# A change to a kernel

A Trainium2 kernel in Tile for eight cores. Each change is traced through the code before it is run; then its result is given, and at the end why.

## The inputs

From the reference program:

~~~python
kernel_name = 'mk_prb_d1_jaxref_r4_0c5936'
_drawn_inputs = setup_float32
def setup_float32(seed: int=0):
    np.random.seed(seed)
    _w = jnp.asarray
    def _L0_attn_setup():
        import jax, jax.numpy as jnp
        import numpy as np
        HIDDEN = 512
        KEY = 512
        EPS = 1e-05
        key = jax.random.key(0)
        k1, k2, k3 = jax.random.split(key, 3)
        B, S = (4, 512)
        x = jax.random.normal(k1, (B, S, HIDDEN), dtype=jnp.float32)
        bq = 1.0 / np.sqrt(HIDDEN)
        qkv = jax.random.uniform(k2, (HIDDEN, KEY * 3), minval=-bq, maxval=bq, dtype=jnp.float32)
        bo = 1.0 / np.sqrt(KEY)
        o_proj = jax.random.uniform(k3, (KEY, HIDDEN), minval=-bo, maxval=bo, dtype=jnp.float32)
        gamma = jnp.ones((HIDDEN,), dtype=jnp.float32)
        beta = jnp.zeros((HIDDEN,), dtype=jnp.float32)
        return {'x': x, 'qkv': qkv, 'o_proj': o_proj, 'gamma': gamma, 'beta': beta}
    _L0_attn_in = _L0_attn_setup()
    def _L0_ffn_setup():
        import jax, jax.numpy as jnp
        import numpy as np
        def _sparsify_2to4(h):
            B, S, I = h.shape
            g = h.reshape(B, S, I // 4, 4)
            a = jnp.abs(g)
            _, idx = jax.lax.top_k(a, 2)
            pos = jnp.arange(4)
            mask = (pos == idx[..., 0:1]) | (pos == idx[..., 1:2])
            return (g * mask.astype(g.dtype)).reshape(B, S, I)
        key = jax.random.key(0)
        k1, k2, k3, k4 = jax.random.split(key, 4)
        B, S, H, I = (4, 512, 512, 2048)
        x = jax.random.normal(k1, (B, S, H), dtype=jnp.float32)
        w_gate = jax.random.normal(k2, (H, I), dtype=jnp.float32) / np.sqrt(H)
        w_up = jax.random.normal(k3, (H, I), dtype=jnp.float32) / np.sqrt(H)
        w_down = jax.random.normal(k4, (I, H), dtype=jnp.float32) / np.sqrt(I)
        return {'x': x, 'w_gate': w_gate, 'w_up': w_up, 'w_down': w_down}
    _L0_ffn_in = _L0_ffn_setup()
    _d = {'L0_attn_x': _L0_attn_in['x'], 'L0_attn_qkv': _L0_attn_in['qkv'], 'L0_attn_o_proj': _L0_attn_in['o_proj'], 'L0_attn_gamma': _L0_attn_in['gamma'], 'L0_attn_beta': _L0_attn_in['beta'], 'L0_ffn_w_gate': _L0_ffn_in['w_gate'], 'L0_ffn_w_up': _L0_ffn_in['w_up'], 'L0_ffn_w_down': _L0_ffn_in['w_down']}
    _x0 = _d['L0_attn_x']
    _d['L0_attn_x'] = jax.random.normal(jax.random.fold_in(jax.random.key(0), 1), (1, 2048, 512), dtype=_x0.dtype)
    del _x0
    return _d
def setup_float32(seed=0):
    import zlib
    import numpy as np
    out = dict(_drawn_inputs(seed))
    spreads = {'L0_attn_gamma': (1.0, 0.6), 'L0_attn_beta': (0.0, 0.526)}
    factors = {'L0_attn_qkv': 3.124, 'L0_attn_o_proj': 2.993}
    for name, (base, spread) in spreads.items():
        noise = np.random.default_rng([zlib.crc32(name.encode()), seed]).standard_normal(out[name].shape)
        drawn = base * np.exp(spread * noise) if base else spread * noise
        out[name] = jnp.asarray(drawn.astype(out[name].dtype))
    for name, factor in factors.items():
        out[name] = (out[name] * factor).astype(out[name].dtype)
    return out
def setup_inputs():
    return {k: jnp.asarray(v).astype(jnp.bfloat16) for k, v in setup_float32(0).items()}
~~~

## The kernel

This version passes the check below.

~~~python
from concourse import mybir
import concourse.bass as bass
from concourse.libnrt import PhysicalAddress
from concourse.replica_groups import get_dma_mask_from_physical, logical_to_physical_core_id
F32 = mybir.dt.float32
BF16 = mybir.dt.bfloat16
I32 = mybir.dt.int32
ALU = mybir.AluOpType
ACTF = mybir.ActivationFunctionType
ENG = mybir.EngineType
AX = mybir.AxisListType
C = 8
R = 256
H = 512
KC = H // 128
NB = 16
ENGINES = 8
EPS = 1e-5
NEG = -1e30
SCALE = 1.0 / (512.0 ** 0.5)
BANKS = [[0], [1], [2], [3, 5], [4, 6, 7]]
PIECES = [[(0, 256), (256, 512)], [(0, 256), (256, 448), (448, 512)]]
def input_shard_spec():
    return {"L0_attn_o_proj": (None, "hbm")}
def kernel(tc, ins, outs):
    nc = tc.nc
    x = ins["L0_attn_x"].rearrange("a (r c) h -> (a c) r h", c=C)
    qkv, wo = ins["L0_attn_qkv"], ins["L0_attn_o_proj"]
    gam, bet = ins["L0_attn_gamma"], ins["L0_attn_beta"]
    w_gate, w_up, w_down = ins["L0_ffn_w_gate"], ins["L0_ffn_w_up"], ins["L0_ffn_w_down"]
    out = outs[0].rearrange("a (t r c) h -> (a t) r c h", t=2, c=C)
    with (
        tc.sbuf_pool(name="once", bufs=1) as P,
        tc.sbuf_pool(name="work", bufs=2) as W,
        tc.psum_pool(name="ps", bufs=5) as PS,
        tc.psum_pool(name="pf", bufs=3) as PF,
    ):
        walls = [P.tile([128, C, 256], BF16, name=n) for n in ("wall_a", "wall_v")]
        zT_all = [
            P.tile([128, C, 16, KC, 8], BF16, name="zT_all0"),
            P.tile([128, C, KC, 128], BF16, name="zT_all1"),
        ]
        z_all = [P.tile([128, 8, H], BF16, name=f"z_all{t}") for t in range(2)]
        o_tiles = [[P.tile([128, C, 256], BF16, name=f"o_all{t}{n}") for n in range(2)] for t in range(2)]
        rows = P.tile([128, 2, H], BF16, name="rows")
        gb = P.tile([128, 128], BF16, name="gb")
        wg = [P.tile([128, KC, 512], BF16, name=f"wg{g}") for g in range(4)]
        wu = [P.tile([128, KC, 512], BF16, name=f"wu{g}") for g in range(4)]
        wd = [P.tile([128, 4, H], BF16, name=f"wd{g}") for g in range(4)]
        def load_w(eng, tiles, w, g, k0=0, k1=KC):
            return eng.dma_start(
                out=tiles[g][:, k0:k1, :],
                in_=w[k0 * 128:k1 * 128, g * 512:(g + 1) * 512].rearrange("(k p) i -> p k i", p=128),
            )
        xt = P.tile([128, 2, H], BF16, name="xt")
        wqv = P.tile([128, 2, 512], BF16, name="wqv")
        wk = P.tile([128, 2, 512], BF16, name="wk")
        wos = P.tile([128, KC, 256], BF16, name="wos")
        def load_gu(g):
            return load_w(nc.sync, wg, w_gate, g), load_w(nc.sync, wu, w_up, g)
        def load_d(g):
            return nc.sync.dma_start(out=wd[g][:], in_=w_down[g * 512:(g + 1) * 512, :].rearrange("(p e) h -> p e h", e=4))
        def hold(inst, producer, why):
            tc.add_manual_dep(
                inst.ins, producer.ins.name,
                mybir.DependencyInfo(mybir.DependencyClass.Sync, mybir.DependencyReason.DATA), reason=why,
            )
        groups = [list(range(C))]
        with (
            tc.collective(
                replica_groups=groups,
                shared_outs=[v[:] for v in walls + zT_all + z_all] + [v[:] for w in o_tiles for v in w],
                sems=7 + len(PIECES[0]) + len(PIECES[1]),
            ) as cc,
            tc.manual_schedule(engines={ENG.PE, ENG.SP, ENG.Pool, ENG.DVE, ENG.Activation}),
        ):
            for arm in tc.SwitchCoreId([ENG.SP], n=128):
                me = arm.logical % C
                hb, half = me // 2, me % 2
                for t in range(2):
                    nc.sync.dma_start(out=xt[:, t, :], in_=x[me, t * 128:(t + 1) * 128, :])
                nc.sync.dma_start(out=wqv[:, 0, :], in_=qkv[hb * 128:(hb + 1) * 128, 0:512])
                for a in range(2):
                    lo = half * 256 + a * 128
                    nc.sync.dma_start(out=wk[:, a, :], in_=qkv[lo:lo + 128, 512:1024])
                    load_w(nc.sync, wg, w_gate, 0, 2 * a, 2 * a + 2)
                nc.sync.dma_start(out=wqv[:, 1, :], in_=qkv[hb * 128:(hb + 1) * 128, 1024:1536])
            load_w(nc.sync, wu, w_up, 0)
            nc.gpsimd.memset(gb[:], 0.0)
            for i, v in enumerate((gam, bet)):
                nc.sync.dma_start(out=gb[4 * i:4 * i + 4, :], in_=v.rearrange("(k p) -> k p", k=KC))
            for i, v in enumerate((gam, bet)):
                nc.sync.dma_start(out=rows[:, i, :], in_=v.rearrange("(a h) -> a h", a=1).broadcast_to([128, H]))
            nc.sync.dma_start(
                out=wos[:],
                in_=wo.rearrange("(k p) o -> p k o", p=128),
            )
            load_w(nc.sync, wg, w_gate, 1)
            load_w(nc.sync, wu, w_up, 1)
            V, G = nc.vector, nc.gpsimd
            sent, o_sems = cc.sems[6], iter(cc.sems[7:])
            iw = P.tile([128, 128], F32, name="iw")
            ip = P.tile([128, 1], I32, name="ip")
            nc.gpsimd.iota(iw[:], pattern=[[1, 128]], base=0, channel_multiplier=0, allow_small_or_imprecise_dtypes=True)
            nc.gpsimd.iota(ip[:], pattern=[[0, 1]], base=0, channel_multiplier=1)
            ipa = P.tile([128, 1], I32, name="ipa")
            ipb = P.tile([128, 1], I32, name="ipb")
            ipf = P.tile([128, 1], F32, name="ipf")
            key = P.tile([128, 1], F32, name="key")
            keyb = P.tile([128, 1], F32, name="keyb")
            onesq = P.tile([128, 128], BF16, name="onesq")
            V.memset(onesq[:], 1.0)
            ramp = P.tile([128, 512], BF16, name="ramp")
            V.memset(ramp[:], 0.0)
            epsb = P.tile([128, 2], F32, name="epsb")
            V.memset(epsb[:, 0:1], EPS)
            V.memset(epsb[:, 1:2], EPS * EPS)
            ident = P.tile([128, 128], BF16, name="ident")
            V.tensor_copy(out=ipf[:], in_=ip[:])
            V.tensor_scalar(out=ident[:], in0=iw[:], scalar1=ipf[:], scalar2=None, op0=ALU.is_equal)
            V.tensor_scalar(out=ipa[:], in0=ip[:], scalar1=15, scalar2=3, op0=ALU.bitwise_and, op1=ALU.logical_shift_left)
            V.tensor_scalar(out=ipb[:], in0=ip[:], scalar1=4, scalar2=None, op0=ALU.logical_shift_right)
            G.tensor_copy(out=key[:], in_=ipa[:])
            G.tensor_copy(out=keyb[:], in_=ipb[:])
            G.tensor_tensor(out=key[:], in0=key[:], in1=keyb[:], op=ALU.add)
            mask8 = P.tile([128, 16, 8], BF16, name="mask8")
            G.tensor_scalar(
                out=mask8[:].rearrange("p t c -> p (t c)"), in0=iw[:], scalar1=key[:], scalar2=NEG, op0=ALU.is_lt, op1=ALU.mult
            )
            pidg = nc.gpsimd.partition_id()
            mask = P.tile([128, 2, 32], BF16, name="mask")
            nc.gpsimd.memset(mask[:, 0, 16:32], 0.0)
            nc.gpsimd.memset(mask[:, 1, 0:16], NEG)
            for j in range(2):
                nc.gpsimd.tensor_copy(
                    out=mask[:, j, 16 * j:16 * j + 16], in_=mask8[:, :, bass.ds(pidg, 1)].rearrange("p t c -> p (t c)")
                )
            stats = P.tile([128, 3, 6], F32, name="stats")
            mv = P.tile([128, 2, 2], F32, name="mv")
            sd = P.tile([128, 2], F32, name="sd")
            rs = P.tile([128, 4, 2], F32, name="rs")
            ratio = P.tile([128, 2], BF16, name="ratio")
            nmr = P.tile([128, 2], F32, name="nmr")
            y = P.tile([128, 2, H], BF16, name="y")
            xn = P.tile([128, 2, H], BF16, name="xn")
            resid = P.tile([128, 2, H], F32, name="resid")
            mean, var = mv[:, :, 0], mv[:, :, 1]
            def rstd(t, i, j):
                V.bn_aggr(out=mv[:, t, :], in_=stats[:, i:j, :])
                nc.scalar.activation(out=sd[:, t:t + 1], in_=var[:, t:t + 1], func=ACTF.Sqrt, bias=epsb[:, 0:1])
            def normalise(t):
                V.reciprocal(out=rs[:, 0, t:t + 1], in_=sd[:, t:t + 1])
                V.tensor_scalar(
                    out=xn[:, t, :], in0=xt[:, t, :], scalar1=mean[:, t:t + 1], scalar2=rs[:, 0, t:t + 1],
                    op0=ALU.subtract, op1=ALU.mult,
                )
            V.bn_stats(out=stats[:, 0, :], in_=xt[:, 0, :])
            rstd(0, 0, 1)
            V.bn_stats(out=stats[:, 1, :], in_=xt[:, 1, 0:256])
            normalise(0)
            V.bn_stats(out=stats[:, 2, :], in_=xt[:, 1, 256:512])
            def transpose4(src, evac, pool=PF, tag="pf"):
                ps = pool.tile([128, KC, 128], BF16, name=tag, tag=tag)
                for k in range(KC):
                    nc.tensor.transpose(ps[:, k, :], src(k), ident[:])
                evac(ps)
            wT = P.tile([128, 4, KC, 128], BF16, name="wT")
            def wt(i, src, evac):
                transpose4(lambda k: src[:, k * 128:(k + 1) * 128], lambda ps: evac(out=wT[:, i, :, :], in_=ps[:]), PS, "sc")
            idle = PS.tile([128, 512], F32, name="sc", tag="sc")
            for _ in range(6):
                nc.tensor.matmul(idle[:], onesq[:], ramp[:], start=True, stop=True)
            xnT = P.tile([128, KC, R], BF16, name="xnT")
            zT = [P.tile([128, 16, KC, 8], BF16, name="zT0"), P.tile([128, KC, 128], BF16, name="zT1")]
            zT_rows = [zT[0][:].rearrange("p r k b -> p k b r"), zT[1][:]]
            xqT = P.tile([128, KC, R], BF16, name="xqT")
            def rows_T(t, n):
                def evac(ps):
                    for k in range(0, KC, n):
                        V.tensor_copy(out=xnT[:, k:k + n, t * 128:(t + 1) * 128], in_=ps[:, k:k + n, :])
                transpose4(lambda k: xn[:, t, k * 128:(k + 1) * 128], evac)
            wt(0, wqv[:, 0, :], nc.scalar.copy)
            rstd(1, 1, 3)
            wt(1, wk[:, 0, :], nc.scalar.copy)
            nc.tensor.matmul(idle[:, 0:256], onesq[:], ramp[:, 0:256], start=True, stop=True)
            rows_T(0, 2)
            wt(2, wk[:, 1, :], nc.scalar.copy)
            normalise(1)
            nc.scalar.activation(out=rs[:, 2, :], in_=var, func=ACTF.Sqrt, bias=epsb[:, 1:2], scale=1.0 + EPS)
            warm = P.tile([128, 1], F32, name="warm")
            nc.scalar.activation(out=warm[:], in_=epsb[:, 0:1], func=ACTF.Silu)
            pa = PS.tile([128, 256], F32, name="sc", tag="sc")
            def query_slice():
                for a in range(2):
                    for k in range(KC):
                        nc.tensor.matmul(pa[:, a * 128:(a + 1) * 128], wT[:, 0, k, :], wT[:, 1 + a, k, :], start=k == 0, stop=k == KC - 1)
            hidden = {0: (P.tile([128, 4, R], BF16, name="h0"), W.tile([128, 4, R], BF16, name="a", tag="a"))}
            gates0 = [PF.tile([128, 2, R], F32, name="pf", tag="pf") for _ in range(2)]
            def gate0(k0, e2, r):
                for e in range(2):
                    for k in (k0, k0 + 1):
                        nc.tensor.matmul(
                            gates0[e2][:, e, r], wg[0][:, k, 2 * e2 + e::4], xnT[:, k, r],
                            start=(k, r.start, e) == (0, 0, 0), stop=k == KC - 1, skip_group_check=True,
                        )
            for k0, e2 in ((0, 0), (0, 1), (2, 0)):
                gate0(k0, e2, slice(0, 128))
            rows_T(1, 4)
            gate0(2, 1, slice(0, 128))
            query_slice()
            wt(3, wqv[:, 1, :], V.tensor_copy)
            for e2 in range(2):
                for k0 in (0, 2):
                    gate0(k0, e2, slice(128, R))
            V.reciprocal(out=rs[:, 2, :], in_=rs[:, 2, :])
            V.tensor_tensor(out=ratio[:], in0=sd[:], in1=rs[:, 2, :], op=ALU.mult)
            wmine = P.tile([128, 2, 256], BF16, name="wmine")
            def project(ps, w, e2):
                for e in range(2):
                    for k in range(KC):
                        nc.tensor.matmul(ps[:, e, :], w[:, k, 2 * e2 + e::4], xnT[:, k, :], start=k == 0, stop=k == KC - 1)
            def project_up(g, e2):
                pu = PS.tile([128, 2, R], F32, name="sc", tag="sc")
                project(pu, wu[g], e2)
                return pu
            def silu(pg):
                s = W.tile([128, 2, R], F32, name="s", tag="s")
                nc.scalar.activation(out=s[:], in_=pg[:], func=ACTF.Silu)
                return s
            up00 = project_up(0, 0)
            silus = [silu(v) for v in gates0]
            nc.scalar.copy(out=wmine[:, 0, :], in_=pa[:])
            ratios = P.tile([128, 2, 128], BF16, name="ratios")
            V.tensor_copy(out=ratios[:], in_=ratio[:, :, None].broadcast_to([128, 2, 128]))
            psr = PS.tile([128, R], F32, name="sc", tag="sc")
            for t in range(2):
                nc.tensor.matmul(psr[:, t * 128:(t + 1) * 128], ratios[:, t, :], ident[:], start=True, stop=True)
            ratioT = P.tile([128, R], BF16, name="ratioT")
            nc.scalar.copy(out=ratioT[:], in_=psr[:])
            psg = PS.tile([128, 2 * KC], F32, name="sc", tag="sc")
            nc.tensor.matmul(psg[:], gb[:], ident[:, 0:2 * KC], start=True, stop=True)
            gbc = P.tile([128, 2 * KC], F32, name="gbc")
            gsc = P.tile([128, KC], F32, name="gsc")
            for t in range(2):
                src, by = xnT[:, :, t * 128:(t + 1) * 128], ratioT[:, None, t * 128:(t + 1) * 128].broadcast_to([128, KC, 128])
                if t == 0:
                    src, by = (v.rearrange("p k (b r) -> p k b r", r=16) for v in (src, by))
                G.tensor_tensor(out=zT_rows[t], in0=src, in1=by, op=ALU.mult)
            V.tensor_copy(out=gbc[:], in_=psg[:])
            V.tensor_scalar(out=gsc[:], in0=gbc[:, 0:KC], scalar1=SCALE, scalar2=None, op0=ALU.mult)
            V.tensor_scalar(out=rs[:, 3, :], in0=rs[:, 0, :], scalar1=1.0, scalar2=None, op0=ALU.add)
            V.scalar_tensor_tensor(out=nmr[:], in0=mean, scalar=-1.0, in1=rs[:, 0, :], op0=ALU.mult, op1=ALU.mult)
            z = P.tile([128, 2, H], BF16, name="z")
            nm2 = P.tile([128, 2], F32, name="nm2")
            V.scalar_tensor_tensor(out=nm2[:], in0=mean, scalar=-1.0, in1=rs[:, 2, :], op0=ALU.mult, op1=ALU.mult)
            for t in range(2):
                nc.scalar.activation(out=z[:, t, :], in_=xt[:, t, :], func=ACTF.Identity, scale=rs[:, 2, t:t + 1], bias=nm2[:, t:t + 1])
            def second_norm(t):
                V.tensor_tensor(out=z[:, t, :], in0=z[:, t, :], in1=rows[:, 0, :], op=ALU.mult)
                V.tensor_tensor(out=y[:, t, :], in0=z[:, t, :], in1=rows[:, 1, :], op=ALU.add)
            def value_slice():
                ps = PS.tile([128, 256], F32, name="sc", tag="sc")
                for k in range(KC):
                    nc.tensor.matmul(ps[:], wT[:, 3, k, :], wos[:, k, :], start=k == 0, stop=k == KC - 1)
                nc.scalar.copy(out=wmine[:, 1, :], in_=ps[:])
            def exchange_weights(i):
                inc = cc.remote_dma_broadcast_einops(walls[i][:], wmine[:, i, :], remote_sem=cc.sems[i], repeat="R p f -> S p R f")
                cc.wait_inc(cc.sems[i], inc, acquire=[walls[i][:]])
            def exchange_keys(t):
                inc = cc.remote_dma_broadcast_einops(
                    zT_all[t][:].rearrange("p c r k b -> p c (r k b)" if t == 0 else "p c k r -> p c (k r)"),
                    zT[t][:].rearrange("p r k b -> p (r k b)" if t == 0 else "p k r -> p (k r)"),
                    remote_sem=cc.sems[2 + t], repeat="R p f -> S p R f",
                )
                cc.wait_inc(cc.sems[2 + t], inc, acquire=[zT_all[t][:]])
            def queries(t):
                for k in range(KC):
                    q = xqT[:, k, t * 128:(t + 1) * 128]
                    G.tensor_scalar(
                        out=q.rearrange("p (b r) -> p b r", r=16) if t == 0 else q, in0=zT_rows[t][:, k],
                        scalar1=gbc[:, k:k + 1], scalar2=gbc[:, KC + k:KC + k + 1], op0=ALU.mult, op1=ALU.add,
                    )
            hs = [P.tile([128, 4, R], BF16, name=f"hs{g}") for g in range(4)]
            marks, counts = {}, {}
            def gate(g, e2):
                if e2 == 0:
                    hidden[g] = (P.tile([128, 4, R], BF16, name=f"h{g}"), W.tile([128, 4, R], BF16, name="a", tag="a"))
                pg = PF.tile([128, 2, R], F32, name="pf", tag="pf")
                project(pg, wg[g], e2)
                return silu(pg)
            def up(g, e2, s, pu=None):
                if pu is None:
                    pu = project_up(g, e2)
                marks[g, e2] = V.tensor_tensor(out=hidden[g][0][:, 2 * e2:2 * e2 + 2, :], in0=s[:], in1=pu[:], op=ALU.mult)
            def gate_up(g, e2):
                up(g, e2, gate(g, e2))
            def magnitude(g, e2):
                h, a = hidden[g]
                nc.scalar.activation(out=a[:, 2 * e2:2 * e2 + 2, :], in_=h[:, 2 * e2:2 * e2 + 2, :], func=ACTF.Abs)
            def compare(g):
                _, a = hidden[g]
                c = W.tile([128, 6, R], BF16, name="c", tag="c")
                counts[g] = (c, W.tile([128, 4, R], BF16, name="t", tag="t"), W.tile([128, 4, R], BF16, name="n", tag="n"))
                V.tensor_tensor(out=c[:, 1:4, :], in0=a[:, 0:3, :], in1=a[:, 1:4, :], op=ALU.is_ge)
                yield
                V.tensor_tensor(out=c[:, 4:6, :], in0=a[:, 0:2, :], in1=a[:, 2:4, :], op=ALU.is_ge)
                yield
                V.tensor_tensor(out=c[:, 0, :], in0=a[:, 0, :], in1=a[:, 3, :], op=ALU.is_lt)
                yield
            def select(g, adds, engs):
                h, _ = hidden[g]
                c, t, n = counts[g]
                adds[0].tensor_tensor(out=t[:, 0:2, :], in0=c[:, 1:3, :], in1=c[:, 4:6, :], op=ALU.add)
                yield
                adds[1].tensor_tensor(out=t[:, 2:4, :], in0=c[:, 4:6, :], in1=c[:, 2:4, :], op=ALU.add)
                yield
                V.tensor_tensor(out=n[:, 0:2, :], in0=t[:, 0:2, :], in1=c[:, 0:2, :], op=ALU.is_gt)
                V.tensor_tensor(out=n[:, 2, :], in0=t[:, 2, :], in1=c[:, 3, :], op=ALU.is_le)
                V.tensor_tensor(out=n[:, 3, :], in0=t[:, 3, :], in1=c[:, 0, :], op=ALU.is_le)
                for e2, eng in enumerate(engs):
                    sl = slice(2 * e2, 2 * e2 + 2)
                    eng.tensor_tensor(out=hs[g][:, sl, :], in0=n[:, sl, :], in1=h[:, sl, :], op=ALU.mult)
                yield
            zK = P.tile([128, KC, 8, C, 16], BF16, name="zK")
            def block_keys(b, k):
                src = zT_all[0][:, :, :, k, b] if b < 8 else zK[:, k, b - 8, :, :]
                return src.rearrange("p c r -> p (c r)")
            def relay(ks, copy):
                for k in ks:
                    copy(out=zK[:, k, :, :, :], in_=zT_all[1][:, :, k, :].rearrange("p c (b r) -> p b c r", r=16))
            load_gu(2)
            load_gu(3)
            exchange_weights(0)
            for t in range(2):
                exchange_keys(t)
            for t in range(2):
                queries(t)
            up(0, 0, silus[0], up00)
            up(0, 1, silus[1])
            value_slice()
            for e2 in range(2):
                magnitude(0, e2)
            for t in range(2):
                second_norm(t)
            silus = [gate(1, e2) for e2 in range(2)]
            up(1, 0, silus[0])
            magnitude(1, 0)
            list(compare(0))
            up(1, 1, silus[1])
            magnitude(1, 1)
            hold(load_d(0), marks[1, 1], "weights behind the exchanges")
            load_d(1)
            list(select(0, (V, V), (G, G)))
            def exchange_values(t):
                inc = cc.remote_dma_broadcast_einops(
                    z_all[t][:],
                    y[:, t, :], remote_sem=cc.sems[4 + t], repeat="R (b t) h -> S (R t) b h", sizes={"b": 8, "t": 16},
                )
                cc.wait_inc(cc.sems[4 + t], inc, acquire=[z_all[t][:]])
            exchange_values(0)
            for t in range(2):
                G.tensor_scalar(
                    out=resid[:, t, :], in0=xt[:, t, :], scalar1=rs[:, 3, t:t + 1], scalar2=nmr[:, t:t + 1], op0=ALU.mult, op1=ALU.add
                )
            gate_up(2, 0)
            magnitude(2, 0)
            list(compare(1))
            gate_up(2, 1)
            hold(load_d(2), marks[2, 1], "weights between the exchanges")
            load_d(3)
            magnitude(2, 1)
            list(select(1, (V, V), (G, G)))
            exchange_weights(1)
            exchange_values(1)
            gate_up(3, 0)
            magnitude(3, 0)
            list(compare(2))
            gate_up(3, 1)
            relay((2,), G.tensor_copy)
            list(select(2, (V, V), (G, G)))
            qT = P.tile([128, KC, R], BF16, name="qT")
            for k2 in range(KC):
                pq = PS.tile([128, R], F32, name="sc", tag="sc")
                for k in range(KC):
                    nc.tensor.matmul(
                        pq[:], walls[0][:, 2 * k + k2 // 2, (k2 % 2) * 128:(k2 % 2) * 128 + 128], xqT[:, k, :],
                        start=k == 0, stop=k == KC - 1,
                    )
                nc.scalar.activation(out=qT[:, k2, :], in_=pq[:], func=ACTF.Copy, scale=gsc[:, k2:k2 + 1])
            magnitude(3, 1)
            relay((0, 3), nc.scalar.copy)
            relay((1,), V.tensor_copy)
            parts = compare(3)
            next(parts)
            nc.scalar.preload_act_table_set("natural_log_exp_and_others")
            mx2 = P.tile([128, 2, R], BF16, name="mx2")
            mx = P.tile([128, R], BF16, name="mx")
            rmax = P.tile([128, 2], F32, name="rmax")
            nmax = P.tile([128, 2, 128], BF16, name="nmax")
            pT = [P.tile([128, 512], BF16, name=f"pT{i}") for i in range(5)]
            psum2 = P.tile([128, NB // 2, R], BF16, name="psum2")
            pair, pexp, bank = {}, {}, {}
            for i, pairs in enumerate(BANKS):
                o = 0
                for m in pairs:
                    bank[m] = i, o
                    o += 2 * (R - 32 * m)
            sbank = {}
            def scores(m):
                i, o = bank[m]
                w = R - 32 * m
                if o == 0:
                    sbank[i] = PS.tile([128, 512], F32, name="sc", tag="sc")
                pair[m] = sbank[i][:, o:o + 2 * w].rearrange("p (j w) -> p j w", j=2)
                pexp[m] = pT[i][:, o:o + 2 * w].rearrange("p (j w) -> p j w", j=2)
                for k in range(KC):
                    for j in range(2):
                        b = 2 * m + j
                        nc.tensor.matmul(
                            pair[m][:, j, 16 * j:], block_keys(b, k), qT[:, k, 16 * b:],
                            start=k == 0 and o == 0 and j == 0, stop=False, skip_group_check=True,
                        )
                nc.tensor.matmul(pair[m][:, :, 0:32], ident[:], mask[:], start=False, stop=False, skip_group_check=True)
            def running_max(m):
                if m == 0:
                    V.tensor_copy(out=mx2[:], in_=pair[m])
                else:
                    V.tensor_tensor(out=mx2[:, :, 32 * m:], in0=pair[m], in1=mx2[:, :, 32 * m:], op=ALU.max)
            for i, pairs in enumerate(BANKS):
                for m in pairs:
                    scores(m)
                for m in pairs:
                    running_max(m)
                if i in (1, 2):
                    next(parts)
                if i == 2:
                    selected = select(3, (G, G), (G, G))
                    for _ in range(2):
                        next(selected)
            V.tensor_tensor(out=mx[:], in0=mx2[:, 0, :], in1=mx2[:, 1, :], op=ALU.max)
            acc = {}
            def columns(t, j):
                if (t, j) not in acc:
                    lo, hi = PIECES[t][j]
                    if t == 0:
                        full = PF.tile([128, H], F32, name="pf", tag="pf")
                        for i, (a, b) in enumerate(PIECES[0]):
                            acc[0, i] = [full[:, a:b], i == 0]
                    else:
                        acc[t, j] = [PS.tile([128, hi - lo], F32, name="sc", tag="sc")[:], True]
                ps, first = acc[t, j]
                acc[t, j][1] = False
                return ps, first
            def down(g, t, j, es=range(4)):
                lo, hi = PIECES[t][j]
                for e in es:
                    ps, first = columns(t, j)
                    nc.tensor.matmul(
                        ps, hs[g][:, e, t * 128:(t + 1) * 128], wd[g][:, e, lo:hi], start=first, stop=False, skip_group_check=True,
                    )
            uT = P.tile([128, KC, R], BF16, name="uT")
            def oproj(t, j, ks=range(KC)):
                lo, hi = PIECES[t][j]
                for k in ks:
                    nc.tensor.matmul(
                        columns(t, j)[0], uT[:, k, t * 128:(t + 1) * 128], walls[1][:, 2 * k + lo // 256, lo % 256:lo % 256 + hi - lo],
                        start=False, stop=False, skip_group_check=True,
                    )
            def pcols(b, t):
                lo, hi = max(16 * b, 128 * t), 128 * (t + 1)
                m, j = b // 2, b % 2
                return pexp[m][:, j, lo - 32 * m:hi - 32 * m], lo - 128 * t
            rinv = P.tile([128, 2, 128], F32, name="rinv")
            lnsum = P.tile([128, 2, 128], F32, name="lnsum")
            def row_sums(t):
                psb = sums[:, 256 + 128 * t:384 + 128 * t]
                if t == 0:
                    parts = [pcols(b, 0) for b in range(8)]
                else:
                    parts = [(psum2[:, m, max(32 * m, 128):256], max(32 * m - 128, 0)) for m in (0, 4, 6)]
                for i, (p, lo) in enumerate(parts):
                    nc.tensor.matmul(psb[:, lo:], onesq[:], p, start=False, stop=i == len(parts) - 1, skip_group_check=True)
                nc.scalar.activation(out=lnsum[:, t, :], in_=psb, func=ACTF.Ln)
                nc.scalar.activation(out=rinv[:, t, :], in_=lnsum[:, t, :], func=ACTF.Exp, scale=-1.0)
            def attend(t, pv, ks):
                blocks = [b for b in range(NB) if 16 * b < 128 * (t + 1)]
                for k in ks:
                    for b in blocks:
                        p, lo = pcols(b, t)
                        nc.tensor.matmul(
                            pv[:, k - ks[0], lo:], z_all[b // 8][:, b % 8, k * 128:(k + 1) * 128], p,
                            start=k == ks[0] and b == 0, stop=b == blocks[-1], skip_group_check=True,
                        )
            def values(t, pv, ks):
                for i in range(0, len(ks), 2):
                    n = min(2, len(ks) - i)
                    V.tensor_tensor(
                        out=uT[:, ks[i]:ks[i] + n, t * 128:(t + 1) * 128], in0=pv[:, i:i + n, :],
                        in1=rinv[:, t:t + 1, :].broadcast_to([128, n, 128]), op=ALU.mult,
                    )
            down(0, 0, 0)
            down(0, 0, 1)
            down(1, 0, 0)
            pm = PF.tile([128, 2, 128], BF16, name="pf", tag="pf")
            for t in range(2):
                nc.tensor.transpose(pm[:, t, :], mx[:, t * 128:(t + 1) * 128], ident[:])
            V.tensor_reduce(out=rmax[:], in_=pm[:], axis=AX.X, op=ALU.max)
            for t in range(2):
                V.tensor_scalar(
                    out=nmax[:, t, :], in0=rmax[:, t:t + 1].broadcast_to([128, 128]), scalar1=-1.0, scalar2=None, op0=ALU.mult
                )
            for _ in selected:
                pass
            down(1, 0, 1)
            sums = PF.tile([128, H], F32, name="pf", tag="pf")
            acc[1, 0] = [sums[:, 0:256], True]
            down(0, 1, 0)
            top = PF.tile([128, R], F32, name="pf", tag="pf")
            for t in range(2):
                nc.tensor.matmul(top[:, t * 128:(t + 1) * 128], nmax[:, t, :], ident[:], start=True, stop=True)
            tops = P.tile([128, R], BF16, name="tops")
            nc.scalar.copy(out=tops[:], in_=top[:])
            def part(m, t):
                return (max(128 - 32 * m, 0), R - 32 * m) if t else (0, 128 - 32 * m)
            def exp_tile(t, ms):
                for m in ms:
                    lo, hi = part(m, t)
                    V.tensor_tensor(
                        out=pair[m][:, :, lo:hi], in0=pair[m][:, :, lo:hi],
                        in1=tops[:, None, 32 * m + lo:32 * m + hi].broadcast_to([128, 2, hi - lo]), op=ALU.add,
                    )
                for m in ms:
                    lo, hi = part(m, t)
                    if m < 4 or m == 5:
                        nc.scalar.activation(out=pexp[m][:, :, lo:hi], in_=pair[m][:, :, lo:hi], func=ACTF.Exp)
                    elif m == 7:
                        nc.scalar.activation(out=pT[4][:, 0:448], in_=sbank[4][:, 0:448], func=ACTF.Exp)
            for m in range(4):
                exp_tile(0, (m,))
            down(1, 1, 0)
            for j in range(2):
                down(2, 0, j)
            for m in range(2):
                exp_tile(1, (m,))
            down(2, 1, 0, (0, 1))
            row_sums(0)
            exp_tile(1, (2,))
            pv = PF.tile([128, KC, 128], F32, name="pf", tag="pf")
            attend(0, pv, (0, 1, 2, 3))
            exp_tile(1, (3, 5))
            values(0, pv, (0, 1, 2, 3))
            exp_tile(1, (4, 6, 7))
            def sum_pairs(eng, ms):
                for m in ms:
                    lo = max(128 - 32 * m, 0)
                    eng.tensor_tensor(out=psum2[:, m, 32 * m + lo:], in0=pexp[m][:, 0, lo:], in1=pexp[m][:, 1, lo:], op=ALU.add)
            def sum_more(eng, m, step, lo):
                eng.tensor_tensor(out=psum2[:, m, lo:], in0=psum2[:, m, lo:], in1=psum2[:, m + step, lo:], op=ALU.add)
            sum_pairs(G, (0, 1, 2))
            sum_more(G, 0, 1, 128)
            def gather_route(arm):
                rank = arm.logical % C
                to = PhysicalAddress.from_phys(logical_to_physical_core_id(arm.logical - rank))
                engines = [i for i in range(16) if get_dma_mask_from_physical(arm.pa.phys, to.phys) >> i & 1]
                return rank, to, sum(1 << i for i in engines[:ENGINES])
            def send(t, j):
                lo, hi = PIECES[t][j]
                n = lo // 256
                omine = P.tile([128, hi - lo], BF16, name=f"omine{t}{j}")
                V.tensor_tensor(out=omine[:], in0=columns(t, j)[0], in1=resid[:, t, lo:hi], op=ALU.add)
                o, s = o_tiles[t][n], next(o_sems)
                part = o[:, :, lo - 256 * n:hi - 256 * n]
                for arm in tc.SwitchCoreId([ENG.Pool, ENG.SP], n=128):
                    me, to, mask = gather_route(arm)
                    cc.remote_dma(
                        part[:, me, :], omine[:], remote_sem=s, local_sem=sent,
                        pid=to.pnc, routing_id=to.rid, dma_engine_mask=mask,
                    )
                    cc.wait_inc(
                        sent, ENGINES, acquire_for_writing=[omine[:]], block_collective=(t, hi) == (1, H),
                    )
                    if me == 0:
                        cc.wait_inc(s, C * ENGINES, acquire=[part])
                        if hi % 256 == 0:
                            nc.sync.dma_start(out=out[t, :, :, 256 * n:hi], in_=o[:])
            for j in range(2):
                down(3, 0, j)
            for j in range(2):
                oproj(0, j)
                send(0, j)
                if j == 0:
                    down(2, 1, 0, (2, 3))
                    down(3, 1, 0)
                    sum_pairs(G, (3, 5))
                    sum_more(G, 2, 1, 128)
                    sum_more(G, 0, 2, 128)
            sum_pairs(V, (4, 6, 7))
            sum_more(V, 4, 1, 160)
            sum_more(V, 6, 1, 224)
            for ks in ((0, 1), (2,), (3,)):
                pv = PS.tile([128, len(ks), 128], F32, name="sc", tag="sc")
                attend(1, pv, ks)
                if ks[0] == 0:
                    row_sums(1)
                values(1, pv, ks)
            oproj(1, 0, (0, 1, 2))
            down(0, 1, 1, (0, 1))
            oproj(1, 0, (3,))
            send(1, 0)
            for j in range(1, len(PIECES[1])):
                for g in range(4):
                    down(g, 1, j, (2, 3) if (g, j) == (0, 1) else range(4))
                oproj(1, j)
                send(1, j)
~~~

## The check

Each version is built for the chip and then run in the instruction-level simulator with its race detector on. The run must end, and the outputs must be finite and agree with the reference within bounds. A version can fail by a data race, a semaphore race, a deadlock, NaN or inf, wrong values, a read of memory that it has not written, or a refusal by the build. The simulator fills memory that was never written with NaN and refuses most reads of bytes that still belong to an earlier tile. Tile gives a tile its slot at its first write; tiles of one tag take their slots in the order in which the code first writes them, while other ready work may be reordered; a deadlock over slots is found when the kernel is built. The race detector takes semaphore waits and drains, with what follows from them, as order. Queue order serves between TensorE's matmuls and transposes, except in the row-tile case below; on another engine it does not order a compute instruction's write after an earlier compute instruction's read, whatever the distance. It also counts as data races, when nothing orders them, two engines on one PSUM bank and 32-partition quadrant, reads included; two matmuls from different row tiles of one tiling mode into one bank and quadrant; and two Pool instructions in which different Q7 cores both read or both write the same 16 partitions, the cores being counted from each operand's start partition. A wait on an engine's compute instruction covers its earlier compute instructions. Most reads of SBUF or PSUM bytes last written under another tensor's name are refused, padding included.

## Change 1, to the kernel above

~~~diff
--- before.py
+++ after.py
@@ -398,6 +398,7 @@
             rmax = P.tile([128, 2], F32, name="rmax")
             nmax = P.tile([128, 2, 128], BF16, name="nmax")
             pT = [P.tile([128, 512], BF16, name=f"pT{i}") for i in range(5)]
+            psum0 = P.tile([128, 4, 128], BF16, name="psum0")
             psum2 = P.tile([128, NB // 2, R], BF16, name="psum2")
             pair, pexp, bank = {}, {}, {}
             for i, pairs in enumerate(BANKS):
@@ -420,8 +421,11 @@
                             pair[m][:, j, 16 * j:], block_keys(b, k), qT[:, k, 16 * b:],
                             start=k == 0 and o == 0 and j == 0, stop=False, skip_group_check=True,
                         )
-                nc.tensor.matmul(pair[m][:, :, 0:32], ident[:], mask[:], start=False, stop=False, skip_group_check=True)
+                if m > 2:
+                    nc.tensor.matmul(pair[m][:, :, 0:32], ident[:], mask[:], start=False, stop=False, skip_group_check=True)
             def running_max(m):
+                if m <= 2:
+                    V.tensor_tensor(out=pair[m][:, :, 0:32], in0=pair[m][:, :, 0:32], in1=mask[:], op=ALU.add)
                 if m == 0:
                     V.tensor_copy(out=mx2[:], in_=pair[m])
                 else:
@@ -475,21 +479,22 @@
             def row_sums(t):
                 psb = sums[:, 256 + 128 * t:384 + 128 * t]
                 if t == 0:
-                    parts = [pcols(b, 0) for b in range(8)]
+                    parts = [(psum0[:, m, 32 * m:], 32 * m) for m in (0, 2)]
                 else:
                     parts = [(psum2[:, m, max(32 * m, 128):256], max(32 * m - 128, 0)) for m in (0, 4, 6)]
                 for i, (p, lo) in enumerate(parts):
                     nc.tensor.matmul(psb[:, lo:], onesq[:], p, start=False, stop=i == len(parts) - 1, skip_group_check=True)
                 nc.scalar.activation(out=lnsum[:, t, :], in_=psb, func=ACTF.Ln)
                 nc.scalar.activation(out=rinv[:, t, :], in_=lnsum[:, t, :], func=ACTF.Exp, scale=-1.0)
-            def attend(t, pv, ks):
+            def attend(t, pv, ks, first=True):
                 blocks = [b for b in range(NB) if 16 * b < 128 * (t + 1)]
+                k0 = ks[0] if first else 0
                 for k in ks:
                     for b in blocks:
                         p, lo = pcols(b, t)
                         nc.tensor.matmul(
-                            pv[:, k - ks[0], lo:], z_all[b // 8][:, b % 8, k * 128:(k + 1) * 128], p,
-                            start=k == ks[0] and b == 0, stop=b == blocks[-1], skip_group_check=True,
+                            pv[:, k - k0, lo:], z_all[b // 8][:, b % 8, k * 128:(k + 1) * 128], p,
+                            start=first and k == ks[0] and b == 0, stop=b == blocks[-1], skip_group_check=True,
                         )
             def values(t, pv, ks):
                 for i in range(0, len(ks), 2):
@@ -543,10 +548,18 @@
             for m in range(2):
                 exp_tile(1, (m,))
             down(2, 1, 0, (0, 1))
+            for m in range(4):
+                V.tensor_tensor(
+                    out=psum0[:, m, 32 * m:], in0=pexp[m][:, 0, 0:128 - 32 * m], in1=pexp[m][:, 1, 0:128 - 32 * m], op=ALU.add
+                )
+            for m in (0, 2):
+                lo = 32 * m + 32
+                V.tensor_tensor(out=psum0[:, m, lo:], in0=psum0[:, m, lo:], in1=psum0[:, m + 1, lo:], op=ALU.add)
+            pv = PF.tile([128, KC, 128], F32, name="pf", tag="pf")
+            attend(0, pv, (0, 1, 2))
             row_sums(0)
+            attend(0, pv, (3,), first=False)
             exp_tile(1, (2,))
-            pv = PF.tile([128, KC, 128], F32, name="pf", tag="pf")
-            attend(0, pv, (0, 1, 2, 3))
             exp_tile(1, (3, 5))
             values(0, pv, (0, 1, 2, 3))
             exp_tile(1, (4, 6, 7))
~~~

### Trace

**Step 1. The hunks.**
- New SBUF tile `psum0`, [128, 4, 128] BF16, 1024 bytes a partition, pool `once`.
- In `scores`, the mask matmul over `pair[m][:, :, 0:32]` now runs only for m > 2. In `running_max`, for m <= 2, VectorE adds `mask` to that PSUM region in place. Banks: the `sc` tiles of m = 0, 1, 2.
- `row_sums(0)` takes two `psum0` slices instead of eight `pcols`.
- `attend` gains `first`, which alters the `pv` index and the `start` flag.
- At the call site: four pair sums and two further sums into `psum0`; `pv` is allocated earlier; `attend(0)` is split around `row_sums(0)`.

**Step 2. Does `psum0` fit?** Bytes per partition, with small tiles padded to 32:
- Shared outputs: walls 8192, zT_all 16384, z_all 16384, o_tiles 16384, together 57344.
- rows 2048 and gb 256 give 59648; wg, wu and wd add 49152, giving 108800.
- xt, wqv, wk, wos 8192; iw 512; six one-column tiles 192; onesq, ramp, epsb, ident, mask8, mask 1952; stats to nmr 256: 119904.
- y, xn, resid 8192; wT, xnT, zT, xqT 10240; warm 32; h0 to h3 8192; wmine to gsc 2112; z and nm2 2080; hs 8192; zK 8192; qT 2048: 169184.
- mx2, mx, rmax, nmax 2080; pT 5120; psum2 4096; uT 2048; rinv and lnsum 2048; tops 512; omine 2048: 187136.
- Pool `work` holds 22528, giving 209664. With `psum0` the total is 210688, against about 208 KiB = 212992 usable. It fits by about 2,100 bytes.

**Step 3. Is the VectorE mask add a legal instruction?** `in0=pair[m][:, :, 0:32]` is fp32 PSUM, `in1=mask[:]` is SBUF, and the output is fp32 PSUM. The Trainium skill, in its PSUM page, allows one PSUM tensor input to a VectorE instruction and 4-byte writes; both are met. The shapes are [128, 2, 32] on each side. `mask` is fully written by GpSimd: row 0 gets 16:32 from memset and 0:16 from the copy, row 1 gets 0:16 from memset and 16:32 from the copy. The operand rules are satisfied.

**Step 4. Who writes every byte that the add reads?** In `scores(0)`, `i, o = 0, 0` and w = 256, so `pair[0]` is the whole 512-column tile seen as [128, 2, 256].
- First trip, k = 0, j = 0: output `pair[0][:, 0, 0:]`, bank columns 0 to 255, start true.
- j = 1, b = 1: output `pair[0][:, 1, 16:]`, bank columns 272 to 511, with moving operand `qT[:, k, 16:]`, 240 wide.
- k = 1, 2, 3 repeat the same two ranges.

Bank columns 256 to 271 are in neither range. Formerly the mask matmul on `pair[m][:, :, 0:32]` covered them: their written bits were clear after the start, so it overwrote them with NEG. The guard `if m > 2:` removes that writer.

**Step 5. Could `start=True` fill the gap?** The PSUM page states that `first_mm` clears only the bits of the zero region and leaves the data as it was. Columns 256 to 271 therefore receive nothing under the new tile's name. No memset of `sbank[0]` stands in the printed code either.

**Step 6. What does the add then meet?** `running_max(0)` begins with `V.tensor_tensor(out=pair[m][:, :, 0:32], in0=pair[m][:, :, 0:32], ...)`. Its j = 1 row reads bank columns 256 to 287, of which 256 to 271 have no writer in this tile. The bank had earlier `sc` owners. Counting first writes, idle is 1, the first three `wt` are 2 to 4, pa 5, the last `wt` 6, up00 7, psr 8, psg 9, up(0,1) 10, the value slice 11, up(1,0) to up(3,1) 12 to 17, the four pq 18 to 21, and sbank[0] 22. With five slots in turn, 22 takes the slot of 17, a [128, 2, 256] fp32 tile that wrote all 512 columns. The bytes read still belong to that `pu` tile. Under another slot choice they would belong to another old tile or be unwritten; either read is refused.

**Step 7. Do m = 1 and m = 2 repeat it?** For m = 1, w = 224, and the j = 1 scores begin at bank column 240, so 224 to 239 are unwritten. For m = 2, w = 192, and 192 to 207 are unwritten. Both are read by the same add. For m = 3 the matmul remains, so its 16 columns are written.

**Step 8. Are the new sums right by themselves?** Trip m = 0 adds `pexp[0][:, 0, 0:128]` and row 1 into `psum0[:, 0, 0:]`; m = 1 adds 96 columns into 32:; m = 3 adds 32 columns into 96:. All were exponentiated by `exp_tile(0, (m,))`. Then m = 0 adds `psum0[:, 1, 32:]` and m = 2 adds `psum0[:, 3, 96:]`. `row_sums(0)` reads index 0 from column 0 and index 2 from column 64, each written. The total matches the eight former blocks, provided the masked columns are zero.

**Step 9. Does the split attention keep its accumulation?** `attend(0, pv, (0, 1, 2))` starts the bank once, at k = 0, b = 0. `row_sums(0)` writes `sums`, another `pf` tile and so another bank. `attend(0, pv, (3,), first=False)` uses k0 = 0, so it targets columns 384 to 511 with bits still clear; b = 0 overwrites all 128 and the rest add. For `attend(1, pv, (2,))`, `first` stays true and k0 is 2, as before. The earlier `pv` waits for `top` to be released by the copy into `tops`, which has no dependence on `pv`. This part is sound.

**Step 10. Weighing.** The mask matmul carried two jobs: adding the mask and initialising the 16 columns that the j = 1 scores skip. The in-place add does the first and reads what the second should have written. The fault is met at m = 0, on every schedule, before any exponent or output. Full-width tiles used these slots earlier. The forecast is a refused read at the first VectorE mask add.

Verdict before the run: it reads memory that it has not written, or goes out of bounds (chance of passing: 3 in 100).

### Result

The version read memory that it had not written, or went out of bounds.

~~~text
concourse.bass_interp.WorkerFailure: Worker process crashed during simulation: 1 (exit code 1), 2 (exit code 1), 3 (exit code 1), 4 (exit code 1), 6 (exit code 1), 7 (exit code 1), 8 (exit code 1)
Worker 1 raised RuntimeError: Attempt to read data for psum tensor sc_1643 (id: 32) accessed memory that's potentially conflicting with
- sc_1580 (line 223, id: 27)
(The other workers' errors are in this exception's `raised`, and on stderr.)
~~~

## Trying a fix

Steps 4 and 6 found it: sc_1643 (id 32) is likely sbank[0], sc_1580 (id 27) the old owner of bank columns 256 to 271. Step 7 names the m = 1, 2 gaps. Widening the j = 1 scores writes all three and keeps VectorE's mask add.

~~~diff
--- before.py
+++ after.py
@@ -418,6 +418,7 @@
                     for j in range(2):
                         b = 2 * m + j
+                        lo = 16 * j if m > 2 else 0
                         nc.tensor.matmul(
-                            pair[m][:, j, 16 * j:], block_keys(b, k), qT[:, k, 16 * b:],
+                            pair[m][:, j, lo:], block_keys(b, k), qT[:, k, 32 * m + lo:],
                             start=k == 0 and o == 0 and j == 0, stop=False, skip_group_check=True,
                         )
~~~

For m up to 2 both rows are now written over all 256 - 32m columns; the clear bits make k = 0 overwrite and the rest add. The 16 extra columns hold finite scores, which the mask turns into about -1e30 and Exp into zero. No tile is added, so the spare bytes stay. What remains is the bf16 rounding of the psum0 sums and a fault in the split attention that the first hid; both look unlikely. Chance of passing: 90 in 100.

The patched version passed the check.

The run confirms that the refused read is gone and the outputs stay within bounds; the patched version was not run on a chip. The patch cures the fault for m = 0, 1 and 2 and adds no ordering device. It gives up sixteen skipped columns in each j = 1 matmul there. Copying `mask[:, 1, 0:16]` into the gap in `running_max`, ahead of the add, should serve too (not run). The `psum0` sums and split attention passed only together with it.

## Why change 1 failed

The rule comes from the message and the check's description: most reads are refused while their bytes still belong to an earlier tile. Before the change, the mask matmul wrote the columns that the j = 1 scores skip, ahead of any read.

A chip would likely not be harmed (not run): the PSUM page says `first_mm` keeps old data readable, those bytes are finite projections, and adding -1e30 swamps them, so the exponent gives 0.

The trace in hindsight. Steps 4 and 6 decided it and hold, as do the gaps in step 7. Recounted: 210688 bytes leave about 2,100 under about 212,800, and `sbank[0]` is the twenty-second `sc` tile. Step 6 took slots in turn as an assumption; step 10 forecast the refusal that the message reports. The trace named no second fault, and the patched version showed none. Steps 8 and 9 called the new sums and the split attention sound, which its pass agrees with.

To carry over. When a PSUM accumulation that also writes columns the other matmuls skip is replaced by an in-place VectorE add, list the columns each remaining matmul writes, with the offset of the second half, and check that any other column the add reads is written first by some instruction.
